# A change to a kernel

A Trainium2 kernel in raw Bass. Each change is traced through the code before it is run; then its result is given, and at the end why.

## The inputs

The reference program's inputs, by name, type and shape:

~~~text
x: float32 [512, 512]
src: int32 [8704]
dst: int32 [8704]
edge_type_4: int32 [8704]
edge_weight: float32 [8704]
L0_gnn_Wqkv: float32 [1536, 512]
L0_gnn_bqkv: float32 [1536]
L0_gnn_Wo: float32 [512, 512]
L0_gnn_bo: float32 [512]
L0_gnn_W1: float32 [512, 512]
L0_gnn_b1: float32 [512]
L0_gnn_g1: float32 [512]
L0_gnn_beta1: float32 [512]
L0_gnn_g2: float32 [512]
L0_gnn_beta2: float32 [512]
L1_gnn_W: float32 [512, 512]
L1_gnn_b: float32 [512]
L2_gnn_self_W: float32 [512, 512]
L2_gnn_self_b: float32 [512]
L2_gnn_rel_W: float32 [4, 512, 512]
L2_gnn_rel_b: float32 [4, 512]
L2_gnn_ln1_w: float32 [512]
L2_gnn_ln1_b: float32 [512]
L2_gnn_W1: float32 [512, 1024]
L2_gnn_b1: float32 [1024]
L2_gnn_W2: float32 [1024, 512]
L2_gnn_b2: float32 [512]
L2_gnn_ln2_w: float32 [512]
L2_gnn_ln2_b: float32 [512]
L3_gnn_Wq: float32 [512, 512]
L3_gnn_Wk: float32 [512, 512]
L3_gnn_Wv: float32 [512, 512]
L3_gnn_Wo: float32 [512, 512]
L3_gnn_ln1_g: float32 [512]
L3_gnn_ln1_b: float32 [512]
L3_gnn_ln2_g: float32 [512]
L3_gnn_ln2_b: float32 [512]
L3_gnn_W1: float32 [512, 256]
L3_gnn_b1: float32 [256]
L3_gnn_W2: float32 [256, 512]
L3_gnn_b2: float32 [512]
~~~

## The kernel

This version passes the check below. Parts that the changes do not touch are left out, as marked.

~~~python
from contextlib import ExitStack
import numpy as np
import concourse.bass as bass
from concourse import mybir
F32, F32R = mybir.dt.float32, mybir.dt.float32r
F16, BF16 = mybir.dt.float16, mybir.dt.bfloat16
I32, U32, I16 = mybir.dt.int32, mybir.dt.uint32, mybir.dt.int16
ALU = mybir.AluOpType
ACT = mybir.ActivationFunctionType
AX_X = mybir.AxisListType.X
P = 128
N = 512
D = 512
T = N // P
K = D // P
# ... lines 16 to 20 left out
HEADS = 8
HD = D // HEADS
ITEMS = HEADS * T
# ... lines 24 to 38 left out
WEIGHTS = ([("w0_q", K, D), ("w0_k", K, D), ("w0_v", K, D), ("w0_o", K, D), ("w0_1", K, D), ("w1", K, D), ("w2_self", K, D)]
# ... lines 40 to 42 left out
W = {name: n for n, (name, _, _) in enumerate(WEIGHTS)}
QUARTERS = [(n, k) for n, (name, ks, _) in enumerate(WEIGHTS) for k in range(ks) if name != "w0_k"]
def psum_plan():
    plan, used = {}, [0] * 8
    def use(name, bank):
        plan[name] = (bank, used[bank])
        used[bank] += 1
    def attention(a):
        for m in range(ITEMS):
            use(("score", a, m), m % 4)
            use(("probT", a, m), 4 + m % 3)
        for p in range(HEADS // 2):
            use(("mix", a, p), 7 if p < 3 else 3)
    def tiles(name, first, n=4):
        for i in range(n):
            use((name, i), first + i % 4)
    for s in range(2):
# ... lines 60 to 66 stand in the diff
    tiles("turn0", 4)
    tiles("countsT", 0)
    tiles("f0", 4)
    tiles("z1", 0)
    tiles("g1", 4)
    tiles("turn1", 0)
    for r in range(4):
        for i in range(4):
            use(("msg", r, i), 4 + i)
    tiles("self2", 0)
    tiles("agg2", 0)
    tiles("turn2", 4)
    tiles("hid2", 0, 8)
    tiles("f2", 4)
# ... lines 81 to 87 stand in the diff
    tiles("hid3", 0, 4)
    tiles("f3", 4)
    return plan
# ... lines 91 to 93 left out
BATCHES = ITEMS // 4
# ... lines 95 to 97 left out
W_LAST = {"w0_q": ("q0", 3), "w0_k": ("k0", 3), "w0_v": ("v0", 3), "w0_o": ("o0", 3), "w0_1": ("f0", 3), "w1": ("g1", 3),
          "w2_self": ("self2", 3), **{f"w2_rel{r}": ("msg", r, 3) for r in range(4)}, "w2_1a": ("hid2", 3), "w2_1b": ("hid2", 7), "w2_2a": ("f2", 3), "w2_2b": ("f2", 3),
          "w3_q": ("q3", 3), "w3_k": ("k3", 3), "w3_v": ("v3", 3), "w3_o": ("o3", 3), "w3_1": ("hid3", 3), "w3_2": ("f3", 3)}
def build(nc, x0, x0t, edges, edge_rows, edge_w, weights, rows_of, cols_of, rel_b, ident_d, iota_d, later_d, out):
# ... lines 102 to 104 left out
    with ExitStack() as ctx:
# ... lines 106 to 118 left out
        bank = [ctx.enter_context(nc.psum_tensor(f"bank{b}", [P, 512], F32)) for b in range(8)]
        ident = sb("ident", [P, P], F32)
        early = region([("iota", [P, 2 * N], F16)], [("call_b", [P, 2, N], I16)])
        iota = early["iota"]
        ident_r = sb("ident_r", [P, P], F32R)
# ... lines 124 to 160 left out
        second = sb("second", [P, 1], F32)
# ... lines 162 to 173 left out
        hidden, rows, whole, counts0, minus, offset = (ab[k] for k in ("hidden", "rows", "whole", "counts0", "minus", "offset"))
# ... lines 175 to 196 left out
        normed = [sem(f"normed{L}") for L in range(10)]
# ... lines 198 to 203 left out
        def wait_freed(eng, name):
            b, n = PLAN[name]
            eng.wait_ge(free[b], n + 1)
        def frees(ins, name):
            ins.then_inc(free[PLAN[name][0]], 1)
            return ins
        def ps(name):
            return bank[PLAN[name][0]]
        def chainer(eng, semaphore):
            count = [0]
            def link(ins):
                count[0] += 1
                ins.then_inc(semaphore, 1)
                eng.wait_ge(semaphore, count[0])
# ... lines 218 to 223 left out
        def _(sp_):
# ... lines 225 to 230 left out
            eng.dma_start(ident[:], ident_d).then_inc(s["ld_ident"], 16)
            eng.wait_ge(s["rows_clear"], 1)
            for n, name in enumerate(("b0_o", "b0_1", "b2_self", "b2_2")):
                eng.dma_start(rows[32 * n:32 * n + 2, :], rows_of[name].to_broadcast([2, D])).then_inc(s["ld_bias"], 16)
# ... lines 235 to 237 left out
            def raw(q):
                n, k = QUARTERS[q]
# ... lines 240 to 248 left out
            eng.dma_start(y[:], weights["w0_k"].rearrange("(k p) n -> p k n", p=P)).then_inc(s["ld_k"], 16)
# ... lines 250 to 256 left out
                eng.wait_ge(scattered[k], 16 * len(range(k, CHUNKS, WINDOW)))
            eng.dma_start(nbias[:], by_tile(bias_dram)).then_inc(s["bias_loaded"], 16)
# ... lines 259 to 265 stand in the diff
                    eng.wait_ge(s["res_ready"], T)
                    load_par(1, "b1")
                    eng.wait_ge(normed[0], T)
# ... lines 269 to 275 left out
                if q == QUARTERS.index((7, 0)):
# ... lines 277 to 279 left out
            for i in range(T):
                if i < T - 2:
                    eng.wait_ge(normed[9], i + 1)
# ... lines 283 to 287 left out
        def _(pool):
            link = chainer(pool, s["pool_chain"])
            def cast(n):
                name, ks, width = WEIGHTS[n]
                if n >= WSLOTS:
                    before = WEIGHTS[n - WSLOTS][0]
                    wait_full(pool, W_LAST[before])
                pool.dma_start(wh[n % WSLOTS][:, 0:ks, 0:width], weights[name].rearrange("(k p) d -> p k d", p=P)).then_inc(s[f"cast{n % 2}"], 16)
            def low(n, parts=None):
                _, ks, width = WEIGHTS[n]
                if n >= 3:
                    pool.wait_ge(s[f"cast{n % 2}"], 16 * (n // 2 - (0 if n % 2 else 1)))
                for k in range(ks) if parts is None else parts:
                    q = QUARTERS.index((n, k))
                    pool.wait_ge(s[f"ld_w{q % 3}"], 16 * (q // 3 + 1))
                    if n < 3:
                        pool.wait_ge(s["w_high"], q + 1)
                    pool.tensor_tensor(wl[n % WSLOTS][:, k, 0:width], wraw[:, q % 3, 0:width], wh[n % WSLOTS][:, k, 0:width],
                                       ALU.subtract).then_inc(s["w_low"], 1)
            pool.memset(minus[:], -18.0).then_inc(s["centre_set"], 1)
            pool.memset(offset[:], 4736.0).then_inc(s["centre_set"], 1)
# ... lines 309 to 315 stand in the diff
                    pool.wait_ge(s["inverse"], c + 1)
                    pool.tensor_scalar(sp[m % SP][:], sp[m % SP][:], scale[:, c:c + 1], 1.0 if mask is None else mask(i), ALU.mult, ALU.mult)\
# ... lines 318 to 323 stand in the diff
                    pool.tensor_tensor(y[:, i, :], x[:, i, :], par[:, slot, :], ALU.add).then_inc(s["res_ready"], 1)
            pool.wait_ge(s["hot_ready"], 2)
            pool.memset(nbias[:], -8.0 * MASK).then_inc(s["bias_init"], 1)
            pool.wait_ge(s["bias_init"], 1)
            for i in range(T):
                link(pool.affine_select(out=nbias[:, i, :], in_=nbias[:, i, :], pattern=[[-1, N]], compare_op=ALU.not_equal,
                                        fill=0.0, base=P * i, channel_multiplier=1))
            pool.dma_start(by_tile(bias_dram), nbias[:]).then_inc(s["bias_cleared"], 16)
            for f in range(K):
                pool.wait_ge(s["x_high"], f + 1)
                pool.wait_ge(s["hot_ready"], RING + 1 + f)
                pool.tensor_tensor(tl[:, f, :], y[:, f, :], th[:, f, :], ALU.subtract).then_inc(s["x_low"], 1)
            pool.wait_ge(s["bias_cleared"], 16)
            for c in range(CHUNKS):
                if c in LOWS_AT:
                    low(*LOWS_AT[c])
# ... lines 340 to 342 left out
                    pool.wait_ge(scattered[c % WINDOW], 16 * (c // WINDOW))
                pool.indirect_dma_start(out=bias_dram, out_offset=bass.IndirectOffsetOnAxis(ap=cell_at[:, c:c + 1], axis=0),
# ... lines 345 to 361 stand in the diff
            pool.wait_ge(normed[3], T)
            low(8)
            cast(9)
            low(9)
            cast(10)
            low(10)
            cast(11)
            low(11)
            cast(12)
            low(12)
            pool.wait_ge(s["bias3_ready"], T)
            pool.wait_ge(ld_par[4], 32)
            for i in range(T):
                pool.tensor_tensor(y[:, i, :], x[:, i, :], par[:, 4, :], ALU.add).then_inc(s["res_ready"], 1)
            cast(13)
            pool.wait_ge(normed[4], T)
            low(13)
            cast(14)
            low(14)
            cast(15)
            low(15)
            cast(16)
            cast(17)
            pool.wait_ge(normed[6], T)
            low(16)
            low(17)
# ... lines 388 to 396 stand in the diff
        def _(pe):
            def begin(name):
                b, n = PLAN[name]
                if n:
                    pe.wait_ge(free[b], n)
            def finish(mm, name):
                mm.then_inc(full[PLAN[name][0]], 1)
            def bias(name, n):
                begin(name)
                pe.matmul(ps(name)[:], masks[:, n, :], add2[:], start=True, stop=False)
            def half_columns(name, w, count, t, src, ln, late):
                w_ready(w)
                for part in range(2):
                    cut = slice(2 * P * part, 2 * P * (part + 1))
                    turned(t, 2 * part)(0)
                    turned(t, 2 * part + 1)(0)
                    for f in range(count):
                        if part == 0:
                            begin((name, f))
                        for k in range(K):
                            weight_h, weight_l = w_tile(w, f)(k)
# ... lines 418 to 421 left out
                        if part == 1:
                            finish(mm, (name, f))
                        elif f in late:
                            turn(t, src, ln, late[f])
            def product(name, left, right, ks=K, start=True, stop=True, ready=None):
                for k in range(ks):
                    if ready is not None:
                        ready(k)
                    (ah, al), (bh, bl) = left(k), right(k)
                    pe.matmul(ps(name)[:], al, bh, start=start and k == 0, stop=False)
                    pe.matmul(ps(name)[:], ah, bl, start=False, stop=False)
                    mm = pe.matmul(ps(name)[:], ah, bh, start=False, stop=stop and k == ks - 1)
                return mm
            def w_ready(n):
                pe.wait_ge(s["w_low"], QUARTERS.index((n, WEIGHTS[n][1] - 1)) + 1)
            def w_tile(n, c=None):
                def get(k):
                    cut = slice(0, WEIGHTS[n][2]) if c is None else slice(c * P, (c + 1) * P)
                    return wh[n % WSLOTS][:, k, cut], wl[n % WSLOTS][:, k, cut]
                return get
            def t_tile(i=None):
                cut = slice(0, N) if i is None else slice(i * P, (i + 1) * P)
                return lambda k: (th[:, k, cut], tl[:, k, cut])
            def chunk(c, total_c, sweep, slot, names, last):
                pe.wait_ge(s["hot_ready"], total_c)
                for n, name in enumerate(names):
# ... lines 448 to 450 left out
                    if last:
                        finish(mm, name)
                if not last:
                    mm.then_inc(s[f"hot_used{sweep}"], 1)
            def sweep(w, blocks, before, names):
                for name in names:
                    begin(name)
# ... lines 458 to 467 left out
                else:
# ... lines 469 to 471 left out
                    for n, name in enumerate(names):
                        i, kind = n % T, n // T
                        for slot in range(RING - 2, RING):
                            mm = pe.matmul(ps(name)[:], hot[:, slot, 0, i * P:(i + 1) * P], hot[:, slot, 1 + kind, :],
# ... lines 476 to 487 stand in the diff
                    ready(i)
                    begin((name, i))
                    finish(product((name, i), t_tile(i), w_tile(w), ks), (name, i))
            def row_tile(name, i, w, add, ready):
                bias((name, i), add)
                finish(product((name, i), t_tile(i), w_tile(w), K, start=False, ready=ready), (name, i))
            def turn(t, src, ln, i):
                pe.wait_ge(normed[ln], i + 1)
                begin((f"turn{t}", i))
                for f in range(K):
                    mm = pe.transpose(ps((f"turn{t}", i))[:, f * P:(f + 1) * P], src[:, i, f * P:(f + 1) * P], ident[:])
                finish(mm, (f"turn{t}", i))
            def turned(t, i):
# ... lines 501 to 507 stand in the diff
                        if q >= ITEMS // 2:
                            break
                        if q % T == 0:
                            pe.wait_ge(s["q_ready"], first + q // T + 1)
                            pe.wait_ge(s["k_ready"], first + q // T + 1)
                        for part, (left, right) in enumerate(((ql, kh), (qh, kl), (qh, kh))):
                            for m in (2 * q, 2 * q + 1):
                                p, i, e, hd = item(m)
                                rows_ = slice(HD * e, HD * e + HD)
                                if part == 0:
                                    begin(("score", a, m))
                                mm = pe.matmul(ps(("score", a, m))[:], left[rows_, p, i * P:(i + 1) * P], right[rows_, p, :],
                                               start=part == 0, stop=part == 2)
                                if part == 2:
                                    finish(mm, ("score", a, m))
                    for t in range(4 * b - 4, 4 * b):
                        if 0 <= t < ITEMS:
                            pe.wait_ge(s["scaled"], base + t + 1)
                            begin(("probT", a, t))
# ... lines 527 to 532 stand in the diff
                        if j == 0:
                            for t in range(PAIR * p + PAIR - 3, PAIR * p + PAIR):
                                wait_freed(pe, ("probT", a, t))
                            if p == 0:
                                pe.wait_ge(s["v_ready"], v_done)
                            begin(name)
                        for e in range(2):
                            hd = 2 * p + e
                            mm = pe.matmul(ps(name)[HD * e:HD * e + HD, :], v[:, j, hd * HD:(hd + 1) * HD],
                                           probT[:, hd % 4, j, :], start=j == 0, stop=j == T - 1, skip_group_check=True)
                        if j == T - 1:
                            finish(mm, name)
            pe.wait_ge(s["centre_set"], 3)
            before = 0
            for c in range(2):
# ... lines 548 to 557 stand in the diff
            for i in range(T):
                row_tile("o0", i, 3, 0, mixed(0, i))
                if i >= 2:
                    turn(0, h, 0, i - 2)
            for i in range(T):
                begin(("countsT", i))
                pe.wait_ge(s["cpl_ready"], T)
                for j in range(T):
                    target, cut = ps(("countsT", i))[:, j * P:(j + 1) * P], slice(i * P, (i + 1) * P)
                    pe.matmul(target, cpl[:, j, cut], ident_r[:], start=True, stop=False)
                    mm = pe.matmul(target, cph[:, j, cut], ident_r[:], start=False, stop=True)
                finish(mm, ("countsT", i))
            w_ready(4)
# ... lines 571 to 576 left out
            def by_source(names, rowh, rowl, high, low, count, ready):
                for k in range(T):
                    ready(k)
                    for f in range(K):
                        if k == 0:
                            begin(names[f])
                        cut = slice(f * P, (f + 1) * P)
                        pe.matmul(ps(names[f])[:], rowl[:, k, cut], high[:, k, :], start=k == 0, stop=False)
                        pe.matmul(ps(names[f])[:], rowh[:, k, cut], low[:, k, :], start=False, stop=False)
                        mm = pe.matmul(ps(names[f])[:], rowh[:, k, cut], high[:, k, :], start=False, stop=k == T - 1)
                        if k == T - 1:
                            finish(mm, names[f])
            by_source([("z1", f) for f in range(K)], rowh1, rowl1, cph, cpl, 0,
                      lambda k: (pe.wait_ge(s["cpl_ready"], k + 1), pe.wait_ge(s["rowl_ready"], k + 1)))
            w_ready(5)
            for i in range(T):
                begin(("g1", i))
                finish(product(("g1", i), t_tile(i), w_tile(5), ready=(lambda k: wait_freed(pe, ("z1", k))) if i == 0 else None), ("g1", i))
# ... lines 595 to 633 left out
            w_ready(12)
            for f in range(4):
                name = ("hid2", 4 + f)
                begin(name)
                finish(product(name, w_tile(12, f), t_tile()), name)
            def first_half(i):
                name, cut = ("f2", i), slice(i * P, (i + 1) * P)
                bias(name, 3)
                product(name, lambda k: (hidh[:, k, cut], hidl[:, k, cut]), w_tile(13), K, start=False, stop=False,
                        ready=(lambda k: pe.wait_ge(s["hidl_ready"], k + 1)) if i == 0 else None)
            def second_half(i):
                name, cut = ("f2", i), slice(i * P, (i + 1) * P)
                finish(product(name, lambda k: (hidh[:, 4 + k, cut], hidl[:, 4 + k, cut]), w_tile(14), K, start=False,
                               ready=(lambda k: pe.wait_ge(s["hidl_ready"], 4 + k + 1)) if i == 0 else None), name)
            w_ready(13)
            first_half(0)
            first_half(1)
            w_ready(14)
# ... lines 652 to 659 left out
            w_ready(15)
            for i in range(T):
# ... lines 662 to 664 left out
                begin(("v3", i))
                turned(3, i)(0)
                finish(product(("v3", i), t_tile(i), w_tile(15), ready=third_turn if i == 2 else None), ("v3", i))
# ... lines 668 to 675 stand in the diff
                finish(product(("o3", i), t_tile(i), w_tile(18), ready=mixed(3, i)), ("o3", i))
                if i >= 2:
                    turn(4, h, 7, i - 2)
            w_ready(19)
            for part in range(2):
                cut = slice(2 * P * part, 2 * P * (part + 1))
                turned(4, 2 * part)(0)
                turned(4, 2 * part + 1)(0)
                for f in range(2):
                    name = ("hid3", 2 * part + f)
                    begin(name)
                    for k in range(K):
                        weight_h, weight_l = w_tile(19, f)(k)
# ... lines 689 to 692 left out
                    finish(mm, name)
                    if part == 0:
                        turn(4, h, 7, 2 + f)
            w_ready(20)
            pe.wait_ge(s["add2_ready"], 4)
            for i in range(T):
                name, cut = ("f3", i), slice(i * P, (i + 1) * P)
                bias(name, 0)
                finish(product(name, lambda k: (hidh[:, k, cut], hidl[:, k, cut]), w_tile(20), 2, start=False,
                               ready=(lambda k: pe.wait_ge(s["hidl_ready"], 8 + i + k + 1)) if i % 2 == 0 else None), name)
        @block.scalar
        def _(act):
            link = chainer(act, s["act_chain"])
            def load_par(slot, name):
                act.dma_start(par[:, slot, :], rows_of[name].to_broadcast([P, D])).then_inc(ld_par[slot], 16)
            def high(name, dst, semaphore):
                wait_full(act, name)
                act.copy(dst, ps(name)[:]).then_inc(semaphore, 1)
# ... lines 711 to 715 left out
            def deviation(L, i, t):
                c = 4 * L + i
                act.wait_ge(summed[L], i + 1)
                link(act.activation(waste[L > 3][:], t, ACT.Square, bias=neg[:, c:c + 1], accum_out=square[:, c:c + 1]))
                act.activation(std[:, c:c + 1], square[:, c:c + 1], ACT.Sqrt, bias=const[:, 0:1], scale=1 / D).then_inc(dev[L], 1)
            def normalise(L, i):
                c = 4 * L + i
# ... lines 723 to 729 stand in the diff
                    act.activation(sp[m % SP][:], sp[m % SP][:], ACT.Exp, bias=peak[:, c:c + 1], scale=-1.0,
                                   accum_out=total[:, c:c + 1]).then_inc(s["exped"], 1)
                def even_row(t):
                    p, i, e, hd = item(t)
                    if hd >= 4:
                        wait_full(act, ("mix", a, p - 2))
                    wait_full(act, ("probT", a, t))
                    frees(act.copy(probT[:, hd % 4, :, i * P:(i + 1) * P],
                                   ps(("probT", a, t))[:].rearrange("p (j n) -> p j n", j=T)), ("probT", a, t))
                for b in range(BATCHES + 1):
                    if b >= 5 and b % 2:
                        mixed(a, (b - 5) // 2)
                    if b < BATCHES:
                        exponent(4 * b)
                    if b:
                        even_row(4 * b - 4)
                    if b < BATCHES:
                        exponent(4 * b + 1)
                    if b:
                        even_row(4 * b - 2)
# ... lines 750 to 755 stand in the diff
                high(("mix", a, p), th[:, p, :], s["th_ready"])
            act.wait_ge(s["row_keys"], 1)
# ... lines 758 to 762 left out
            for k in range(4):
                cut = slice(k * E // 4, (k + 1) * E // 4)
                act.dma_start(keyb[:, cut], keys_dram[:, cut].to_broadcast([P, E // 4])).then_inc(ld_keys[k], 16)
            def weight_high(q):
                n, k = QUARTERS[q]
# ... lines 768 to 778 left out
            def nearest(source, slot, to):
                link(act.activation(whole[:, slot, :], source, ACT.Identity, bias=const[:, 1:2], scale=1 / BASE))
                act.activation(to, whole[:, slot, :], ACT.Identity, bias=const[:, 2:3]).then_inc(s["hi_ready"], 1)
            for i in range(T):
                wait_full(act, ("counts", 0, i))
                frees(act.copy(packed[:, i, :], ps(("counts", 0, i))[:]), ("counts", 0, i))
# ... lines 785 to 789 left out
            act.wait_ge(s["unpacked"], 8)
            for b in range(8):
                wait_full(act, ("counts", 1, b))
                if b >= 4:
                    act.wait_ge(s["unpacked"], 8 + b - 3)
                nearest(ps(("counts", 1, b))[:], b % 2, packed[:, b % 4, :])
            for f in range(K):
# ... lines 797 to 807 stand in the diff
                act.copy(cph[:, i, :], call_of[i // 2][:, i % 2, :]).then_inc(s["cph_ready"], 1)
            deviation(0, 0, h[:, 0, :])
# ... lines 810 to 814 left out
            for i in range(T):
                wait_full(act, ("countsT", i))
                frees(act.activation(nbias[:, i, :], ps(("countsT", i))[:], ACT.Identity, accum_out=deg[:, 1, i:i + 1]), ("countsT", i))
            for i in range(T):
                wait_freed(act, ("countsT", i))
                act.sem_inc(s["counts_back"], 1)
# ... lines 821 to 884 left out
            for f in range(8):
# ... lines 886 to 888 left out
                frees(act.activation(hidden[:, f % 4, :], ps(("hid2", f))[:], ACT.Gelu, bias=cols[:, 8 + f:9 + f]), ("hid2", f))
# ... lines 890 to 906 left out
            act.wait_ge(s["res_ready"], 2 * T)
            act.dma_start(par[0:2, 4, :], rows_of["b3_2"].to_broadcast([2, D])).then_inc(s["ld_bias"], 16)
# ... lines 909 to 917 stand in the diff
            turned(4, 0)
            deviation(7, 2, h[:, 2, :])
            turned(4, 1)
            deviation(7, 3, h[:, 3, :])
            def half_hidden(part, f):
                name, cut = ("hid3", 2 * part + f), slice(2 * P * part, 2 * P * (part + 1))
                wait_full(act, name)
                frees(act.activation(hidden[:, f, cut], ps(name)[:, 0:2 * P], ACT.Relu, bias=cols[:, 16 + f:17 + f]), name)
# ... lines 926 to 941 left out
        def _(dve):
            link = chainer(dve, s["dve_chain"])
            def low(name, dst, highs, count):
                dve.wait_ge(highs, count)
                frees(dve.tensor_tensor(dst[0], ps(name)[:] if dst[2] is None else dst[2](ps(name)[:]), dst[1], ALU.subtract), name)
            def turned(t, i):
                cut = slice(i * P, (i + 1) * P)
                low((f"turn{t}", i), (tl[:, :, cut], th[:, :, cut], lambda a: a.rearrange("p (f n) -> p f n", f=K)),
                    s["th_ready"], (4, 12, 16, 20, 28)[t] + i + 1)
            def sum_done(L, i):
                c = 4 * L + i
                dve.tensor_scalar(neg[:, c:c + 1], total_z[:, c:c + 1], -1 / D, None, ALU.mult).then_inc(summed[L], 1)
# ... lines 954 to 965 left out
            def affine(L, i, gain, add):
                nm, r = reciprocal_of(L, i)
                link(dve.scalar_tensor_tensor(out=h[:, i, :], in0=h[:, i, :], scalar=nm, in1=par[:, gain, :], op0=ALU.add, op1=ALU.mult))
                dve.scalar_tensor_tensor(out=h[:, i, :], in0=h[:, i, :], scalar=r, in1=par[:, add, :], op0=ALU.mult, op1=ALU.add)\
                    .then_inc(normed[L], 1)
# ... lines 971 to 977 left out
            def shift_of(L, i):
                c = 4 * L + i
                nm, r = reciprocal_of(L, i)
                dve.tensor_tensor(shift[:, c:c + 1], nm, r, ALU.mult).then_inc(shifted[L], 1)
            def standard(L, i):
                nm, r = reciprocal_of(L, i)
                dve.tensor_scalar(x[:, i, :], h[:, i, :], nm, r, ALU.add, ALU.mult).then_inc(normed[L], 1)
            dve.wait_ge(s["ld_edge"], 16)
            link(dve.tensor_copy(ef[:], ei[:]))
            src, dst, typ = ef[:, 0, :], ef[:, 1, :], ef[:, 2, :]
# ... lines 988 to 1001 left out
            def settle(c, group, half):
                dve.wait_ge(s["dups"], group * 2 + (half + 1))
                at = c + 2 * half
                dve.scalar_tensor_tensor(out=cell_at[:, bass.ds(at, 2)], in0=dup[:, bass.ds(at, 2)], scalar=OUT_OF_RANGE,
                                         in1=key[:, bass.ds(at, 2)], op0=ALU.mult, op1=ALU.add).then_inc(s["placed"], 1)
            def build_chunk(j, slot):
                dve.tensor_scalar(hot[:, slot, 0, :], iota[:, 0:N], ef[:, 0, bass.ds(j, 1)], None, ALU.is_equal)
                dve.tensor_scalar(hot[:, slot, 1:3, :].rearrange("p a n -> p (a n)"), iota[:], pair_dst[:, bass.ds(j, 1)],
                                  digit[:, bass.ds(j, 1)], ALU.is_equal, ALU.mult).then_inc(s["hot_ready"], 1)
# ... lines 1011 to 1027 left out
            dve.sem_inc(s["const_ready"], 1)
# ... lines 1029 to 1034 left out
            def bias_rows(raw, rows_, count):
                dve.tensor_copy(add2[rows_, :], raw).then_inc(s["add2_ready"], 1)
                dve.wait_ge(s["add2_ready"], count + 1)
                dve.scalar_tensor_tensor(out=add2[rows_, :], in0=add2[rows_, :].bitcast(F32), scalar=second[rows_, :], in1=raw, op0=ALU.mult,
                                         op1=ALU.add).then_inc(s["add2_ready"], 1)
            def build_masks():
                link(dve.tensor_scalar(masks[:].rearrange("p a n -> p (a n)"), iota[:, 0:4 * P], 0.0, None, ALU.mult))
                for n in range(4):
                    rows_ = slice(32 * n, 32 * n + 2)
                    dve.tensor_scalar(masks[rows_, n, :], iota[rows_, 0:P], 0.0, 1.0, ALU.mult, ALU.add).then_inc(s["masks_ready"], 1)
# ... lines 1045 to 1065 left out
            def rest_of(pair, tile, count):
                dve.wait_ge(s["hi_ready"], count)
                dve.scalar_tensor_tensor(out=counts0[:, pair, 0, tile, :], in0=counts0[:, pair, 1, tile, :], scalar=-BASE,
                                         in1=packed[:, 4 * pair:4 * pair + 4, :][:, tile, :], op0=ALU.mult, op1=ALU.add)\
                    .then_inc(s["unpacked"], 1)
# ... lines 1071 to 1079 left out
            def new_rest(b):
                name = ("counts", 1, b)
                dve.wait_ge(s["hi_ready"], 8 + b + 1)
                frees(dve.scalar_tensor_tensor(out=packed[:, 4 + b % 4, :], in0=packed[:, b % 4, :], scalar=-BASE, in1=ps(name)[:], op0=ALU.mult, op1=ALU.add), name)
            def both_sums(b):
                pair, i = b // 4, b % 4
                dve.scalar_tensor_tensor(out=counts[:, pair, 1, i, :], in0=packed[:, b % 4, :], scalar=2 * MIDDLE, in1=counts0[:, pair, 1, i, :],
                                         op0=ALU.add, op1=ALU.add)
                wait_freed(dve, ("counts", 1, b))
                dve.scalar_tensor_tensor(out=counts[:, pair, 0, i, :], in0=packed[:, 4 + b % 4, :], scalar=2 * MIDDLE, in1=counts0[:, pair, 0, i, :],
                                         op0=ALU.add, op1=ALU.add).then_inc(s["unpacked"], 1)
# ... lines 1091 to 1094 left out
            new_rest(0)
            mark_two(second_left, 1)
            dve.sem_inc(s["dups_done"], 1)
            new_rest(1)
            both_sums(0)
            new_rest(2)
            both_sums(1)
            new_rest(3)
            both_sums(2)
            both_sums(3)
# ... lines 1105 to 1130 stand in the diff
                link(dve.tensor_tensor(to[:], to[:], counts[:, 1, 0, both, :], ALU.add))
                link(dve.tensor_tensor(to[:], to[:], counts[:, 1, 1, both, :], ALU.add))
# ... lines 1133 to 1152 stand in the diff
                    wait_full(dve, name)
                    if m >= SP:
                        wait_full(dve, ("probT", a, m - SP))
                    frees(dve.tensor_tensor_reduce(sp[m % SP][:], ps(name)[:], nbias[:, item(m)[1], :], -HD ** -0.5, 3e38, ALU.add, ALU.min,
                                                   peak[:, c:c + 1]), name)
                def inverse_of(t):
                    c = base + t
                    dve.wait_ge(s["exped"], c + 1)
                    dve.reciprocal(scale[:, c:c + 1], total[:, c:c + 1]).then_inc(s["inverse"], 1)
                def odd_row(t):
                    p, i, e, hd = item(t)
                    if hd >= 4:
                        wait_full(dve, ("mix", a, p - 2))
                    wait_full(dve, ("probT", a, t))
# ... lines 1167 to 1173 stand in the diff
                        if b >= 5 and b % 2:
                            mixed(a, (b - 5) // 2)
                        peak_of(4 * b + 1)
                    if b:
                        odd_row(4 * b - 3)
                    if b < BATCHES:
                        inverse_of(4 * b)
                        peak_of(4 * b + 2)
                        inverse_of(4 * b + 1)
                    if b:
                        odd_row(4 * b - 1)
# ... lines 1185 to 1190 stand in the diff
                mixed(a, 3)
            def mixed(a, p):
                base = 0 if a == 0 else 24
                low(("mix", a, p), (tl[:, p, :], th[:, p, :], None), s["th_ready"], base + p + 1)
# ... lines 1195 to 1201 stand in the diff
            dve.wait_ge(ld_par[2], 16)
            dve.wait_ge(ld_par[3], 16)
# ... lines 1204 to 1225 left out
            def scaled_low(i):
                dve.wait_ge(s["rowh_ready"], i + 1)
                dve.scalar_tensor_tensor(out=rowl1[:, i, :], in0=x[:, i, :], scalar=deg[:, 3, i:i + 1], in1=rowh1[:, i, :],
                                         op0=ALU.mult, op1=ALU.subtract).then_inc(s["rowl_ready"], 1)
# ... lines 1230 to 1245 left out
            def message_add(r, i):
                name = ("msg", r, i)
                wait_full(dve, name)
                dve.tensor_tensor(ps(name)[:], ps(name)[:], rel_add[:, r, :], ALU.add).then_inc(s["msg_added"], 1)
            def message_low(r, i):
# ... lines 1251 to 1253 left out
                dve.sem_inc(s["msgl_ready"], 1)
# ... lines 1255 to 1302 left out
            def mask_and_log(i):
                dve.wait_ge(s["log_ready"], i + 1)
                dve.scalar_tensor_tensor(out=nbias[:, i, :], in0=y[:, i, :], scalar=8.0, in1=nbias[:, i, :], op0=ALU.mult,
                                         op1=ALU.add).then_inc(s["bias3_ready"], 1)
# ... lines 1307 to 1330 left out
            def hid_low(f, count):
                dve.wait_ge(s["hidh_ready"], count)
                dve.tensor_tensor(hidl[:, f, :], hidden[:, f % 4, :], hidh[:, f, :], ALU.subtract).then_inc(s["hidl_ready"], 1)
# ... lines 1334 to 1352 left out
            def value_rows(i):
                wait_full(dve, ("v3", i))
                frees(dve.tensor_copy(v[:, i, :], ps(("v3", i))[:]), ("v3", i))
                wait_freed(dve, ("v3", i))
                dve.sem_inc(s["v_ready"], 1)
# ... lines 1358 to 1362 left out
            dve.wait_ge(s["ld_bias"], 80)
            wait_full(dve, ("f2", T - 1))
# ... lines 1365 to 1373 stand in the diff
            centre(7, 1, ("o3", 1), x[:, 1, :])
            affine(7, 0, 2, 3)
# ... lines 1376 to 1382 left out
            def half_low(part, f):
                cut = slice(2 * P * part, 2 * P * (part + 1))
                dve.wait_ge(s["hidh_ready"], 8 + 2 * part + f + 1)
                dve.tensor_tensor(hidl[:, f, cut], hidden[:, f, cut], hidh[:, f, cut], ALU.subtract).then_inc(s["hidl_ready"], 1)
# ... lines 1387 to 1403 left out
            for i in (T - 2, T - 1):
                nm, r = reciprocal_of(9, i)
                dve.tensor_scalar(x[:, i, :], h[:, i, :], nm, r, ALU.add, ALU.mult).then_inc(s["end_normed"], 1)
# ... lines 1407 to 1455 left out
~~~

## The check

Each version is built for the chip and then run in the instruction-level simulator with its race detector on. The run must end, and the outputs must be finite and agree with the reference within bounds. A version can fail by a data race, a semaphore race, a deadlock, NaN or inf, wrong values, a read of memory that it has not written, or a refusal by the build. The simulator fills memory that was never written with NaN and refuses most reads of bytes that still belong to an earlier tile.

## Change 1, to the kernel above

~~~diff
--- before.py
+++ after.py
@@ -60,7 +60,8 @@
         for b in range(8):
             use(("counts", s, b), b)
     tiles("q0", 0)
-    tiles("k0", 4)
+    for f in range(K):
+        use(("k0", f), 7 if f else 4)
     tiles("v0", 0)
     attention(0)
     tiles("o0", 0)
@@ -81,7 +82,8 @@
     tiles("turn3", 0)
     tiles("v3", 4)
     tiles("q3", 0)
-    tiles("k3", 4)
+    for f in range(K):
+        use(("k3", f), 7 if f else 4)
     attention(3)
     tiles("o3", 0)
     tiles("turn4", 4)
@@ -259,7 +261,7 @@
             eng.wait_ge(s["bias_loaded"], 16)
             eng.dma_start(x[:], x0.rearrange("(i p) d -> p i d", p=P)).then_inc(s["ld_x"], 16)
             for q in range(8, len(QUARTERS)):
-                if q == QUARTERS.index((6, 3)):
+                if q == QUARTERS.index((5, 2)):
                     eng.wait_ge(s["cph_ready"], T)
                     eng.wait_ge(s["cpl_ready"], T)
                     load_par(4, "g0_2")
@@ -309,7 +311,7 @@
             pool.wait_ge(s["centre_set"], 2)
             pool.memset(offset[0:4, :], 4768.0).then_inc(s["centre_set"], 1)
             pool.memset(rows[:], 0.0).then_inc(s["rows_clear"], 1)
-            def scale_rows(a, base, mask, work):
+            def scale_rows(a, base, mask, work, asked):
                 for m in range(ITEMS):
                     p, i, e, hd = item(m)
                     c = base + m
@@ -318,6 +320,8 @@
                         .then_inc(s["scaled"], 1)
                     if m in work:
                         low(*work[m])
+                    if m in asked:
+                        cast(asked[m])
             def next_residual(a, slot):
                 wait_full(pool, ("score", a, ITEMS - 1))
                 for i in range(T):
@@ -345,17 +349,14 @@
                                         in_=ewn[:, c:c + 1], in_offset=None,
                                         bounds_check=CELLS - 1, oob_is_err=False).then_inc(scattered[c % WINDOW], 16)
             cast(3)
-            pool.wait_ge(s["call_summed"], 2)
-            low(3)
-            cast(4)
-            cast(5)
-            scale_rows(0, 0, None, {4 + 3 * j: (n, [f]) for j, (n, f) in enumerate((n, f) for n in (4, 5) for f in range(K))})
+            scale_rows(0, 0, None, {6 + 3 * j: (n, [f]) for j, (n, f) in enumerate((n, f) for n in (3, 4) for f in range(K))}, {11: 4, 14: 5})
             pool.wait_ge(s["ld_x"], 16)
             pool.wait_ge(ld_par[1], 16)
             next_residual(0, 1)
             cast(6)
             cast(7)
             pool.wait_ge(normed[2], T)
+            low(5)
             low(6)
             low(7)
             cast(8)
@@ -388,9 +389,8 @@
             cast(18)
             low(18)
             cast(19)
-            cast(20)
             scale_rows(3, ITEMS, lambda i: deg[:, 4, i:i + 1],
-                       {4 + 3 * j: (n, [f]) for j, (n, f) in enumerate([(19, 0), (19, 1), (19, 2), (19, 3), (20, 0), (20, 1)])})
+                       {4 + 3 * j: (n, [f]) for j, (n, f) in enumerate([(19, 0), (19, 1), (19, 2), (19, 3), (20, 0), (20, 1)])}, {11: 20})
             pool.wait_ge(ld_par[1], 48)
             next_residual(3, 1)
         @block.tensor
@@ -476,12 +476,14 @@
                                            start=False, stop=slot == RING - 1, skip_group_check=True)
                         finish(mm, name)
             def columns(name, w, ready, ks=K, n=K):
-                if w != W["w0_k"]:
-                    w_ready(w)
+                w_ready(w)
                 ready(0)
                 for f in range(n):
                     begin((name, f))
                     finish(product((name, f), w_tile(w, f), t_tile(), ks), (name, f))
+            def key_column(name, w, f):
+                begin((name, f))
+                finish(product((name, f), w_tile(w, f), t_tile()), (name, f))
             def rows(name, w, ready, ks=K):
                 w_ready(w)
                 for i in range(T):
@@ -501,7 +503,7 @@
                 return lambda k: wait_freed(pe, (f"turn{t}", i)) if k == 0 else None
             def mixed(a, i):
                 return lambda k: wait_freed(pe, ("mix", a, k)) if i == 0 else None
-            def attention(a, base):
+            def attention(a, base, keys, w):
                 first, v_done = 4 * (a // 3), 4 * (a // 3 + 1)
                 for b in range(BATCHES + 2):
                     for q in (2 * b, 2 * b + 1):
@@ -527,6 +529,8 @@
                             for j in range(T):
                                 mm = pe.transpose(ps(("probT", a, t))[:, j * P:(j + 1) * P], sp[t % SP][:, j * P:(j + 1) * P], ident[:])
                             finish(mm, ("probT", a, t))
+                    if b < K - 1:
+                        key_column(keys, w, b + 1)
                     quarters = [(p, j) for p in range(HEADS // 2) for j in range(T) if min(2 * p + 3 + j // 2, BATCHES + 1) == b]
                     for p, j in quarters:
                         name = ("mix", a, p)
@@ -548,10 +552,11 @@
                 sweep(1 + c, CBLOCKS[c], before, [("counts", c, b) for b in range(8)])
                 before += CBLOCKS[c] * RING
             columns("q0", 0, lambda i: pe.wait_ge(s["x_low"], K))
-            columns("k0", 1, lambda i: pe.wait_ge(s["k_low"], K))
+            pe.wait_ge(s["k_low"], K)
+            key_column("k0", 1, 0)
             rows("v0", 2, lambda i: None)
             pe.wait_ge(s["ld_ident"], 16)
-            attention(0, 0)
+            attention(0, 0, "k0", 1)
             pe.wait_ge(s["add2_ready"], 2)
             pe.wait_ge(s["masks_ready"], 4)
             w_ready(3)
@@ -668,8 +673,9 @@
                 if i == 0:
                     turn(3, x, 6, 2)
             columns("q3", 16, lambda i: None)
-            columns("k3", 17, lambda i: None)
-            attention(3, ITEMS)
+            w_ready(17)
+            key_column("k3", 17, 0)
+            attention(3, ITEMS, "k3", 17)
             w_ready(18)
             for i in range(T):
                 begin(("o3", i))
@@ -723,7 +729,7 @@
                 act.wait_ge(shifted[L], i + 1)
                 act.activation(x[:, i, :], h[:, i, :], ACT.Identity, bias=shift[:, c:c + 1], scale=rstd[:, c:c + 1]).then_inc(normed[L], 1)
                 act.wait_ge(normed[L], i + 1)
-            def attention(a, base):
+            def attention(a, base, key_high):
                 def exponent(m):
                     wait_freed(act, ("score", a, m))
                     c = base + m
@@ -750,6 +756,8 @@
                     if b < BATCHES:
                         exponent(4 * b + 2)
                         exponent(4 * b + 3)
+                    if b < K - 1:
+                        key_high(b + 1)
                 for p in range(2, HEADS // 2):
                     mixed(a, p)
             def mixed(a, p):
@@ -797,11 +805,13 @@
                 wait_full(act, ("q0", f))
                 act.activation(qh[:, f, :], ps(("q0", f))[:], ACT.Identity, bias=cols[:, f:f + 1]).then_inc(s["q_high"], 1)
             act.wait_ge(s["hi_ready"], 16)
-            act.wait_ge(s["add2_ready"], 2)
-            for f in range(K):
+            def first_key_high(f):
+                if f == 1:
+                    act.wait_ge(s["add2_ready"], 2)
                 wait_full(act, ("k0", f))
                 act.activation(kh[:, f, :], ps(("k0", f))[:], ACT.Identity, bias=cols[:, 4 + f:5 + f]).then_inc(s["k_high2"], 1)
-            attention(0, 0)
+            first_key_high(0)
+            attention(0, 0, first_key_high)
             roots_next()
             act.wait_ge(s["call_summed"], T)
             for i in range(T):
@@ -909,9 +919,10 @@
             turned(3, 3)
             for f in range(K):
                 high(("q3", f), qh[:, f, :], s["q_high"])
-            for f in range(K):
+            def key_high(f):
                 high(("k3", f), kh[:, f, :], s["k_high2"])
-            attention(3, ITEMS)
+            key_high(0)
+            attention(3, ITEMS, key_high)
             roots_next()
             deviation(7, 0, h[:, 0, :])
             deviation(7, 1, h[:, 1, :])
@@ -1105,26 +1116,6 @@
             for f in range(K):
                 dve.wait_ge(s["k_high"], f + 1)
                 dve.tensor_tensor(wl[1][:, f, :], y[:, f, :], wh[1][:, f, :], ALU.subtract).then_inc(s["k_low"], 1)
-            new_rest(4)
-            both_sums(4)
-            build_masks()
-            dve.wait_ge(s["ld_ident"], 16)
-            link(dve.tensor_reduce(second[:], ident[:, 1::32], AX_X, ALU.add))
-            link(dve.tensor_scalar(second[:], second[:], -1.0, None, ALU.mult))
-            new_rest(5)
-            both_sums(5)
-            dve.wait_ge(s["ld_bias"], 64)
-            bias_rows(rows[:], slice(0, P), 0)
-            for b in (6, 7):
-                new_rest(b)
-                both_sums(b)
-            link(dve.tensor_copy(ident_r[:], ident[:]))
-            def part_low(name, f, dst, top, add, highs, done):
-                dve.wait_ge(highs, f + 1 if name[-1] == "0" else K + f + 1)
-                frees(dve.scalar_tensor_tensor(out=dst[:, f, :], in0=ps((name, f))[:], scalar=add, in1=top[:, f, :], op0=ALU.add,
-                                               op1=ALU.subtract), (name, f))
-                wait_freed(dve, (name, f))
-                dve.sem_inc(done, 1)
             def call_sum(half):
                 both, to = slice(2 * half, 2 * half + 2), call_of[half]
                 link(dve.tensor_tensor(to[:], counts[:, 0, 0, both, :], counts[:, 0, 1, both, :], ALU.add))
@@ -1133,20 +1124,39 @@
                 for i in (2 * half, 2 * half + 1):
                     cut = slice(i * P, (i + 1) * P)
                     dve.tensor_tensor(to[:, i % 2, cut], to[:, i % 2, cut], ident[:], ALU.add).then_inc(s["call_summed"], 1)
-            dve.wait_ge(s["unpacked"], 16)
-            call_sum(1)
+            def part_low(name, f, dst, top, add, highs, done):
+                dve.wait_ge(highs, f + 1 if name[-1] == "0" else K + f + 1)
+                frees(dve.scalar_tensor_tensor(out=dst[:, f, :], in0=ps((name, f))[:], scalar=add, in1=top[:, f, :], op0=ALU.add,
+                                               op1=ALU.subtract), (name, f))
+                wait_freed(dve, (name, f))
+                dve.sem_inc(done, 1)
+            new_rest(4)
             dve.wait_ge(s["ld_cols"], 16)
             for f in range(K):
                 part_low("q0", f, ql, qh, cols[:, f:f + 1], s["q_high"], s["q_ready"])
-            for f in range(K):
+            def first_key_low(f):
                 part_low("k0", f, kl, kh, cols[:, 4 + f:5 + f], s["k_high2"], s["k_ready"])
+            both_sums(4)
+            new_rest(5)
+            both_sums(5)
+            first_key_low(0)
+            for b in (6, 7):
+                new_rest(b)
+                both_sums(b)
+            build_masks()
+            dve.wait_ge(s["ld_ident"], 16)
+            link(dve.tensor_reduce(second[:], ident[:, 1::32], AX_X, ALU.add))
+            link(dve.tensor_scalar(second[:], second[:], -1.0, None, ALU.mult))
+            link(dve.tensor_copy(ident_r[:], ident[:]))
+            dve.wait_ge(s["ld_bias"], 64)
+            bias_rows(rows[:], slice(0, P), 0)
             dve.wait_ge(ld_par[0], 16)
             for i in range(T):
                 wait_full(dve, ("v0", i))
                 frees(dve.tensor_tensor(v[:, i, :], ps(("v0", i))[:], par[:, 0, :], ALU.add), ("v0", i))
                 wait_freed(dve, ("v0", i))
                 dve.sem_inc(s["v_ready"], 1)
-            def attention(a, base):
+            def attention(a, base, key_low):
                 dve.wait_ge(s["bias_loaded" if a == 0 else "bias3_ready"], 16 if a == 0 else T)
                 def peak_of(m):
                     name, c = ("score", a, m), base + m
@@ -1167,7 +1177,7 @@
                     frees(dve.tensor_copy(probT[:, hd % 4, :, i * P:(i + 1) * P],
                                           ps(("probT", a, t))[:].rearrange("p (j n) -> p j n", j=T)), ("probT", a, t))
                 for b in range(BATCHES + 1):
-                    if b:
+                    if b >= K:
                         inverse_of(4 * b - 1)
                     if b < BATCHES:
                         peak_of(4 * b)
@@ -1185,6 +1195,9 @@
                     if b < BATCHES:
                         peak_of(4 * b + 3)
                         inverse_of(4 * b + 2)
+                    if b < K - 1:
+                        inverse_of(4 * b + 3)
+                        key_low(b + 1)
                 mixed(a, 2)
                 if a == 0:
                     call_sum(0)
@@ -1195,7 +1208,12 @@
             def call_low(i):
                 dve.wait_ge(s["cph_ready"], i + 1)
                 dve.tensor_tensor(cpl[:, i, :], call_of[i // 2][:, i % 2, :], cph[:, i, :], ALU.subtract).then_inc(s["cpl_ready"], 1)
-            attention(0, 0)
+            def first_keys_low(f):
+                if f == 2:
+                    dve.wait_ge(s["unpacked"], 16)
+                    call_sum(1)
+                first_key_low(f)
+            attention(0, 0, first_keys_low)
             call_low(0)
             call_low(1)
             dve.wait_ge(s["ld_x"], 16)
@@ -1365,9 +1383,10 @@
             bias_rows(par[0:2, 4, :], slice(0, 2), 2)
             for f in range(K):
                 part_low("q3", f, ql, qh, 0.0, s["q_high"], s["q_ready"])
-            for f in range(K):
+            def key_low(f):
                 part_low("k3", f, kl, kh, 0.0, s["k_high2"], s["k_ready"])
-            attention(3, ITEMS)
+            key_low(0)
+            attention(3, ITEMS, key_low)
             dve.wait_ge(ld_par[2], 48)
             dve.wait_ge(ld_par[3], 48)
             centre(7, 0, ("o3", 0), x[:, 0, :])
~~~

### Trace

1. Hunks in order.
 - Plan: k0 and k3 move from banks 4..7 to f0 in bank 4, f1..f3 in bank 7.
 - Sync: the wait on cph_ready/cpl_ready moves from quarter (6,3) to (5,2).
 - Pool: `scale_rows` gains `asked` casts; the wait on call_summed goes; low(3), cast(4), low(4), cast(5), low(5) and cast(20) move.
 - PE: `columns` always waits w_ready; key columns 1..3 run inside attention blocks b=0..2.
 - ACT: key_high(b+1) ends blocks 0..2; the add2_ready wait sits at f==1.
 - DVE: q0 lows move before both_sums(4), k0 low 0 before new_rest(6), masks and add2 after both_sums(7), call_sum(1) into block 1; inverse_of(4b+3) is pulled forward for b<3.

2. Does bank 7's plan order match execution? Plan: counts(0,7), counts(1,7), k0 1, 2, 3, then mix 0, 1, 2. PE runs key 1, 2, 3 at b=0, 1, 2. Mix 0 starts at min(0+3+0//2, 9)=3. The orders agree. Bank 4: counts(1,4), k0 0, probT 0, 3, ...; k0 0 precedes attention, and probT 0 comes at b=1. Banks 5 and 6 go straight from counts(1,5/6) to probT 1 and 2. In attention 3, bank 4 has v3 0, k3 0, probT 0; bank 7 has v3 3, k3 1..3, mix. `value_rows` frees all v3 banks. Each `begin` waits for exactly the predecessor count, so PE and the readers do not meet in a bank.

3. Start-up on DVE. new_rest(4) needs hi_ready 13. ACT's nearest(4..7) waits unpacked 9..12, given by both_sums(0..3), all earlier. The q0 lows need q_high 1..4, which ACT issues after the nearest work; PE q0 needs only banks 0..3. PE k0 0 needs counts(1,4) freed, done by new_rest(4). first_key_low(0) needs k_high2 1; ACT's f=0 path no longer waits for add2_ready. With that wait kept at f=0 there would be a cycle, since bias_rows now follows first_key_low(0). PE v0 needs q0 freed, also done. No cycle here.

4. Block b=0. PE: scores 0..3 (k_ready 1), no transposes, key 1 after counts(1,7) freed. ACT: exponents 0..3, then key_high(1), whose add2_ready 2 was given before DVE entered attention. DVE: peaks 0..3, inverse 0, 1, 2, 3 (exped 4 is already on ACT's path), key_low(1) at k_high2 2. Pool reaches scaled 4.

5. Block b=1. PE: scores 4..7, transposes 0..3 with scaled 1..4. probT 3 needs probT 0 freed by ACT's even_row(0). Then key 2 needs key 1 freed, which DVE did at b=0. ACT's key_high(2) comes after even rows 0 and 2, DVE's key_low(2) after odd rows 1 and 3. Nothing in PE's path before key 2 needs that key_low. Block 2 repeats this with key 3, and its score q=4 needs k_ready 2, already met. Scores q=8 (b=4) and q=12 (b=6) need 3 and 4, met after blocks 1 and 2.

6. Are inverses skipped or doubled? Index 3, 7, 11 are done at the ends of b=0, 1, 2. The head `if b >= K` begins at b=4 with index 15 and ends at b=8 with 31. Each index occurs once and in order, so inverse reaches 32 as before.

7. Th and tl are now read by key columns inside attention. The first overwrite is mixed(a,0), which waits on full mix 0; PE is in order and finishes key 3 before mix 0. The matmuls start and complete in program order by the Trainium skill's TensorE page, so full mix 0 covers those reads.

8. Weights. `asked` casts 4 at m=11 and 5 at m=14, before their lows. W_LAST of w0_k is ("k0",3), produced at PE b=2. If WSLOTS is 3, cast(4) waits for it; PE needs only scaled 8 to get there, and pool has given 11 or 12. Cast(20) waits similarly on k3 3. low(3) runs at m=6, 9, 12, 15 and low(4) at 18, 21, 24, 27; low(19) at m=4 and low(20) from m=16, after cast(20). The cast counts 16, 16, 32 for n=3, 4, 5 keep their order. WSLOTS itself is left out.

9. Sync. QUARTERS skips n=1, so (5,2)=18 and (6,3)=23. Low through quarter 15 happens in attention, so raw 16 and 17 can go out. At 18 sync waits for cph/cpl, res_ready and normed[0], none of which need w_low above 16. f0 needs w_low 16. No stall there.

10. Is low(5) behind `normed[2]` a deadlock? g1 needs w_low 20. normed[2] must then be computed before g1. The norms run to 9; 7 follows o3, 9 is the last and closes layer 3 after 8. The same shape makes 0 and 1 layer 0's inner norms and 2 its closing one, with 3 after g1. This agrees with low(8), a relation weight, waiting on normed[3] before messages. The deciding lines are left out, but this numbering leaves no cycle.

11. Shared bytes. `iota` and `call_b` share a region: call_sum(1) writes call_b. build_masks, the last printed iota reader, now runs before attention and call_sum(1) at block 1, on the same engine. The `link` waits that follow build_masks on that engine come before call_sum(1), so this is closed. `counts` half 1 is read later, during attention; half 0 was already read after attention and is interleaved with it, so an overlay by probT or sp is unlikely.

12. The removed call_summed 2 wait before low(3): by m=6, inverse 7 implies both_sums(7) and bias_rows were issued ahead; call_sum(1) may still run. `wl[3 % WSLOTS]` could matter only if it overlaid counts or call_b; counts' half 0 outlived low(3) in the earlier version too. call_b shares with iota by the printed line.

13. kh[:,0] is now written before add2_ready 2, and ql and kl[:,0] before the last both_sums. Would they overlay `rows`, `packed` or `counts0`? The allocations are left out. The kept wait at f==1 guards slices 1..3 only. This is the largest unclosed point, and no printed line shows an overlap.

14. part_low waits: k0 f+1, k3 K+f+1, matching one k_high2 increment per key. add2 is read by PE only after its own wait for 2. Operands are of the same kinds as before.

15. Weighing: bank order, block dependencies, inverse counts and cast order all close. The riskiest new access is the early kh[:,0] write, whose layout is unseen. For bank 7, `begin` with the plan's counts closes the matter. The forecast is a pass, with a race through an overlay as the alternative.

Verdict before the run: it passes the check (chance of passing: 66 in 100).

### Result

The version failed with a semaphore race.

~~~text
SemaphoreRace: Pool (I-723) waits for semaphore $128 cast1 >= 32, which can be met by Pool (I-660) (incremented it to 32) and also by Pool (I-720) (incremented it to 48): on hardware the wait may pass after either.
~~~

## Trying a fix

In `low(n)`, weight 5 gives the wait `cast1 >= 32` (Pool I-723). `cast(3)`, `cast(5)` and `cast(7)` raise `cast1` to 16, 32 and 48: I-660 is `cast(5)` at m=14, I-720 is `cast(7)`. The change moved `low(5)` behind `cast(7)`. No wait for 32 precedes I-720, so its increments are ordered neither after I-723 nor after those of I-660, and the DMAs may mix. The repair tried here puts `cast(7)` behind the wait for 32. Moving that cast leaves `low(5)` behind `next_residual`, whose `res_ready` sync needs before quarter 18. The similar `low(3, [3])` at m=15, after `cast(5)`, is safe: its earlier parts waited for 16 before that cast. `low(4)`, `low(19)` and `low(20)` have no unawaited later cast of their parity ahead of them.

~~~diff
--- before.py
+++ after.py
@@ -355,7 +355,7 @@
             next_residual(0, 1)
             cast(6)
-            cast(7)
             pool.wait_ge(normed[2], T)
             low(5)
+            cast(7)
             low(6)
             low(7)
~~~

Pool passes the wait for 32 before it issues `cast(7)`, so the increment to 48 is ordered after it. `low(7)` still follows its cast, and nothing before `g1` needs weight 7, so no new cycle is expected. The count of casts and the tiles stay as they are. What remains is a second fault that the race hid, most likely an overlay in a left-out allocation touched by the early key writes or a late sum. Chance of passing: 80 in 100.

The patched version passed the check.

The run confirms that `cast(7)` behind `low(5)` removes the reported race, and that no second fault shows in this check; the patched version was not run on a chip. The patch cures the fault and keeps the rest of the change. It gives up having cast 7 in flight during the wait on `normed[2]` and the subtractions of `low(5)`. No other printed place needs the same mend.

## Why change 1 failed

The rule that decides the case is that an increment which a wait did not count, and which could stand in for one that it did, must be ordered after that wait, or after the increments that it did count. The Trainium skill's DMA page gives the hardware reason: each of 16 engines posts its own +1, so early completions of a later DMA can stand in for missing ones of an earlier DMA. It reports stale partitions from this on trn2.

Before the change, `low(5)` ran inside `scale_rows`, ahead of `cast(7)`. In the failing version it could subtract a `wh` tile that had not fully landed. A chip is exposed too, although the work between the two casts makes it unlikely.

The trace in hindsight. Step 8 went wrong. It closed with "The cast counts 16, 16, 32 for n=3, 4, 5 keep their order" and stopped at n=5. The targets are right, but it did not ask which casts are already issued when each wait runs. Step 10 looked directly at the moved `low(5)`, but only as a possible deadlock behind `normed[2]`.

Writing out the Pool order from the hunk would have shown it: cast(5) at m=14, cast(6), cast(7), then `low(5)` with its target `16 * (5 // 2)` on the semaphore that cast(7) also raises.

Step 15 repeated the error of step 8 when it counted cast order among the points that close, and it named the early `kh[:,0]` write as riskiest. The patched version keeps that write, and it passed the check.

To carry over. When a consumer of a DMA is moved later on its queue, list every DMA issued before its wait that increments the same semaphore. With two alternating semaphores, it is enough that the engine that issues load n+2 passes one wait for the full count of load n before it issues it. A later wait for the same count is then safe too, as `low(3, [3])` shows.
